# A change to a kernel

A Trainium2 kernel in raw Bass. Each change is traced through the code before it is run; then its result is given, and at the end why.

## The inputs

The reference program's inputs, by name, type and shape:

~~~text
x: float32 [3125, 256]
src: int32 [103125]
dst: int32 [103125]
L0_gnn_Wq: float32 [256, 256]
L0_gnn_Wk: float32 [256, 256]
L0_gnn_Wv: float32 [256, 256]
L0_gnn_ln_g: float32 [256]
L0_gnn_ln_b: float32 [256]
L0_gnn_W1: float32 [256, 1024]
L0_gnn_b1: float32 [1024]
L0_gnn_alpha: float32 [1024]
L0_gnn_W2: float32 [1024, 256]
L0_gnn_b2: float32 [256]
L0_mix_Wqkv: float32 [768, 256]
L0_mix_bqkv: float32 [768]
L0_mix_Wproj: float32 [256, 256]
L0_mix_bproj: float32 [256]
L0_mix_temperature: float32 [1, 8, 1, 1]
L0_ffn_Wr: float32 [256, 8]
L0_ffn_br: float32 [8]
L0_ffn_ln_g: float32 [8, 256]
L0_ffn_ln_b: float32 [8, 256]
L0_ffn_W1: float32 [8, 256, 1024]
L0_ffn_b1: float32 [8, 1024]
L0_ffn_W2: float32 [8, 1024, 256]
L0_ffn_b2: float32 [8, 256]
~~~

## The kernel

This version passes the check below. Parts that the changes do not touch are left out, as marked.

~~~python
from contextlib import ExitStack
import numpy as np
import concourse.bass as bass
from concourse import mybir
F32 = mybir.dt.float32
BF16 = mybir.dt.bfloat16
I32 = mybir.dt.int32
ALU = mybir.AluOpType
ACT = mybir.ActivationFunctionType
AX = mybir.AxisListType
ds = bass.ds
N = 3125
F = 256
FC = F // 128
TP = 125
NT = N // TP
U = 5
HG = 4
DG = F // HG
HM = 8
DM = F // HM
NPAIR = DM * (DM - 1) // 2
PB = 124
NPB = NPAIR // PB
V1 = DM + 1
EDGES = 2 * 50000 + N
# ... lines 27 to 33 left out
L = 8
NB = -(-EDGES // L)
NBP = -(-NB // 128)
TILES = -(-(NB - 1 + N) // 128)
N_STEPS = TILES + NT - 1
# ... lines 39 to 42 left out
AHEAD = 4
# ... lines 44 to 48 left out
HW = HM // 2 * V1
# ... lines 50 to 56 left out
NMT = (2 * N + NEX * (MT - 1)) // MT
# ... lines 58 to 61 left out
SCALE = float(DM) ** 0.25
# ... lines 63 to 74 left out
def bcast(ap, *shape):
    return ap.broadcast_to(list(shape))
# ... lines 77 to 103 left out
    def sb(self, name, shape, dt=F32):
        return self.stack.enter_context(self.nc.sbuf_tensor(name, list(shape), dt))
# ... lines 106 to 125 left out
def stage_project(nc, a, t):
    R = 3
# ... lines 128 to 131 left out
    with Memory(nc) as s:
# ... lines 133 to 153 left out
        before, last_tile = s.sb("before", [NT, TILES]), s.sb("last_tile", [NT, 3])
# ... lines 155 to 165 left out
        xn_ready, turned, xnT_ready, kv_made, kv_ready, q_made, q_ready = (
            s.sem("p_" + n) for n in ("xn", "turned", "xnT", "kv_made", "kv", "q_made", "q"))
# ... lines 168 to 176 left out
        def load_x(eng, part):
            at = slice(PARTS[part], PARTS[part + 1])
            for part_rows in (slice(0, WIDE), slice(WIDE, TP)):
                eng.dma_start(t.x_all[part_rows, at, :], a["x"].rearrange("(t p) f -> p t f", p=TP)[part_rows, at, :]
                              ).then_inc(x_in[part], 16)
        def store(eng, table, u, tile, done):
            for part in (slice(0, WIDE), slice(WIDE, TP)):
                eng.dma_start(table[u * TP + part.start:u * TP + part.stop, :], tile[u % R][part, :]).then_inc(done[u % R], 16)
        @block.sync
        def _(sp):
# ... lines 187 to 195 left out
            for at, name, pad, part in zip(edges, ("src", "dst"), (1, 0), (3, 4)):
                rest = EDGES - full * C
                whole, after = (a[name][first:first + n * C].rearrange("(p c) -> p c", c=C) for first, n in ((0, full), (C, full - 1)))
                for rows_ in (slice(0, WIDE), slice(WIDE, full)):
# ... lines 200 to 209 left out
            for u in range(NT):
# ... lines 211 to 214 left out
                if u == 0:
                    sp.wait_ge(fills_ready, 1)
                    sp.dma_start(t.q_tab[N:N + 128, :], zero[:, :]).then_inc(fixed_out, 16)
# ... lines 218 to 241 left out
        def _(dve):
# ... lines 243 to 247 left out
            def spread_of(g):
                at = slice(GROUPS[g], GROUPS[g + 1])
                dve.wait_ge(stats_done, GROUPS[g + 1])
                finish_stats(dve, order, st[:, at, :], mean[:, at], var[:, at], tmp[:, :, at]).then_inc(var_ready, 1)
            def inverse_of(g):
                at = slice(GROUPS[g], GROUPS[g + 1])
# ... lines 254 to 280 left out
            def numbers():
                dve.wait_ge(small_in, 8 * 16)
                order(dve.tensor_scalar(t.pcol[:, :], t.pcol[:, :], -float(1 + N), None, ALU.add))
                order(dve.scalar_tensor_tensor(blk[:, :], bcast(t.pcol[:, :], 128, NBP), float(NBP), blk[:, :], ALU.mult, ALU.add))
# ... lines 285 to 292 left out
            def ends():
                order(dve.tensor_copy(past_at[:, :], split(edges[1])[:, 1:, 0]))
                order(dve.scalar_tensor_tensor(past_at[:, :], past_at[:, :], 1.0, blk[:, :], ALU.add, ALU.add))
                order(dve.tensor_copy(step_to[:, :, 2 * T3C:].bitcast(F32), past_at[:, :].unsqueeze(2)))
# ... lines 297 to 309 left out
            def within_row():
                dve.wait_ge(fine_made, 1)
                order(dve.tensor_scalar(fine_le[:, :], fine_ps, own_thr[0:TILES, :], None, ALU.is_le))
                dve.tensor_reduce(fine[:, :], fine_le[:, :], AX.X, ALU.add).then_inc(fine_ready, 1)
# ... lines 314 to 321 left out
            def windows_passed():
                dve.wait_ge(firsts, 1)
                order(dve.tensor_scalar(before[:, :], win_ps, win_end[:, :], None, ALU.is_lt))
                order(dve.tensor_reduce(last_tile[:, 0:1], before[:, :], AX.X, ALU.add))
# ... lines 326 to 391 left out
        def _(act):
# ... lines 393 to 395 left out
            def root(g):
                at = slice(GROUPS[g], GROUPS[g + 1])
                act.wait_ge(var_ready, g + 1)
                act.activation(std[:, at], var[:, at], ACT.Sqrt).then_inc(std_ready, 1)
            def keep_q(u):
# ... lines 401 to 403 left out
                act.activation(q_t[j][0:TP, :], q_ps[u % 2][:, 0:F], ACT.Copy).then_inc(q_ready, 1)
            def keep_late(i):
                what, b, c = banks[i]
                act.wait_ge(late_turned, i + 1)
                if what == "mix":
                    to, src = t.w_late[:, b, c * 384:(c + 1) * 384], late_ps[:, 0:384]
                else:
                    to, src = t.wproj[:, b, :], late_ps[:, 0:F]
                act.activation(to, src, ACT.Copy).then_inc(late_kept, 1)
            def load_late(u):
# ... lines 414 to 423 left out
                elif u == 7:
                    act.dma_start(x.pair4[:, :], a["c_pair4"]).then_inc(x.c_in, 16)
                    act.dma_start(x.pairT[:, :, :], a["c_pairT"]).then_inc(x.c_in, 16)
# ... lines 427 to 433 left out
            for u in range(NT):
                load_late(u)
                act.wait_ge(turned, u + 1)
                act.activation(t.xnT[:, u, :], turn_ps[u % 2][:, :, :].rearrange("p k n -> p (k n)"), ACT.Copy).then_inc(xnT_ready, 1)
# ... lines 438 to 450 left out
        def _(pe):
            def turn(u):
                pe.wait_ge(xn_ready, u + 1)
                wait(pe, xnT_ready, u - 1)
                for k in range(FC):
                    last = pe.transpose(turn_ps[u % 2][:, k, :], xn_t[u % R][0:TP, k * 128:(k + 1) * 128], t.ident[0:TP, 0:TP])
                last.then_inc(turned, 1)
            def turn_late(i):
# ... lines 459 to 462 left out
                for j, o in enumerate(MIX_BLOCKS[c] if what == "mix" else range(2)):
                    last = pe.transpose(late_ps[:, j * 128:(j + 1) * 128], (wst if what == "mix" else wpst)[:, o, b * 128:(b + 1) * 128],
                                        t.ident[:, :])
                last.then_inc(late_turned, 1)
# ... lines 467 to 497 left out
class Unit:
    def __init__(self, s, name, scratch, turn_ps, arrived, src, grow, factor):
        self.arrived, self.src, self.grow, self.factor, self.turn_ps = arrived, src, grow, factor, turn_ps
        self.sq, self.nrm, self.unit, self.rest, self.parts, self.turned_parts = scratch
# ... lines 502 to 505 left out
    def scratch(s):
        return [[s.sb(f"u_{name}{j}", shape, dt) for j in range(2)] for name, shape, dt in (
            ("sq", [TP, F], F32), ("nrm", [TP, 5, HM], F32), ("unit", [TP, F], F32), ("rest", [TP, F], F32),
            ("parts", [TP, HM, 3, DM], BF16), ("T", [3 * DM, HM, 128], BF16))]
    def heads(self, ap):
        return ap.rearrange("p (h d) -> p h d", h=HM)
# ... lines 512 to 514 left out
    def dve_sum(self, dve, u):
        dve.wait_ge(self.order, u * 3 + 1)
        dve.tensor_reduce(self.nrm[u % 2][:, 0, :], self.heads(self.sq[u % 2][:, :]), AX.X, ALU.add).then_inc(self.order, 1)
# ... lines 518 to 521 left out
    def act_root(self, act, u):
# ... lines 523 to 525 left out
        act.activation(self.nrm[u % 2][:, 3, :], self.nrm[u % 2][:, 2, :], ACT.Exp, scale=-0.5).then_inc(self.rooted, 1)
# ... lines 527 to 529 left out
    def dve_scale(self, dve, u):
        dve.wait_ge(self.order, u * 3 + 3)
        dve.tensor_tensor(self.heads(self.unit[u % 2][:, :]), self.heads(self.src(u)),
                          bcast(self.nrm[u % 2][:, 4, :].unsqueeze(2), TP, HM, DM), ALU.mult).then_inc(self.scaled, 1)
    def act_round(self, act, u):
        act.wait_ge(self.scaled, u + 1)
        act.activation(self.parts[u % 2][:, :, 0, :], self.heads(self.unit[u % 2][:, :]), ACT.Copy).then_inc(self.rounded, 1)
    def dve_rest(self, dve, u):
        dve.wait_ge(self.rounded, u + 1)
        dve.tensor_tensor(self.heads(self.rest[u % 2][:, :]), self.heads(self.unit[u % 2][:, :]), self.parts[u % 2][:, :, 0, :],
                          ALU.subtract).then_inc(self.rest_ready, 1)
    def act_middle(self, act, u):
        act.wait_ge(self.rest_ready, u + 1)
        act.activation(self.parts[u % 2][:, :, 1, :], self.heads(self.rest[u % 2][:, :]), ACT.Copy).then_inc(self.middle, 1)
# ... lines 544 to 547 left out
    def pe_turn(self, pe, u, identb):
        pe.wait_ge(self.split, u + 1)
        wait(pe, self.ready, u)
        for h in range(HM):
# ... lines 552 to 554 left out
    def act_turn_out(self, act, u):
        act.wait_ge(self.turned, u + 1)
        act.activation(self.turned_parts[u % 2][:, :, 0:TP], self.turn_ps[:, :, 0:TP], ACT.Copy).then_inc(self.ready, 1)
def load_step(eng, table, s, most):
    return eng.value_load(table[0:1, ds(s, 1)], min_val=0, max_val=most)
def micro_steps(n, c):
# ... lines 561 to 564 left out
    out = [("coef", 0, i - COEF_MICRO - KEEP)] if i < COEF_MICRO + KEEP + HM + 2 else []
# ... lines 566 to 571 left out
def stage_edges_and_mix(nc, a, t):
    x = t.mix
    with Memory(nc) as s:
# ... lines 575 to 586 left out
        own = s.sb("own", [128, L, HG])
# ... lines 588 to 590 left out
        act_sum = s.sb("act_sum", [128, HG * (DG + 1)])
        part = [s.sb(f"part{i}", [128, HG * (DG + 1)]) for i in range(3)]
        xn_flat, taken = t.xn_buf[:, :, :].rearrange("p t f -> p (t f)"), [9 * F]
        def spare(parts, *shape):
            at, size = taken[0], int(np.prod(shape))
            taken[0] += size
            flat = xn_flat[0:parts, at:at + size]
            names = "abc"[:len(shape)]
            return flat if len(shape) == 1 else flat.rearrange(f"p ({' '.join(names)}) -> p {' '.join(names)}", **dict(zip(names[1:], shape[1:])))
        kv = [spare(TP, 2 * F) for j in range(2)]
        qT = [spare(128, 2, FC, TP) for j in range(2)]
        yT = [spare(128, FC, TP) for j in range(2)]
        biased = spare(TP, F)
        x_tile = [spare(TP, F) for j in range(2)]
        ksq = [s.sb(f"ksq{j}", [TP, F]) for j in range(2)]
        level_flat = kv[0][0:1, :]
# ... lines 607 to 613 stand in the diff
        inv = s.sb("y_inv", [128, FC, TP])
        tile_banks = [s.ps(f"tile_bank{i}", [128, 512]) for i in range(2)]
        bank_t = s.ps("bank_t", [128, 512])
        turn_ps = bank_t[0:3 * DM, :].bitcast(BF16).rearrange("p (h n) -> p h n", h=HM)
        bank_f, bank_g, bank_l, bank_o, bank_f2 = (s.ps(n, [128, 512]) for n in ("bank_f", "bank_g", "bank_l", "bank_o", "bank_f2"))
        q_ps = [b[:, 0:F] for b in tile_banks]
        where_ps, local_ps = ([tile_banks[(n + 1 - AHEAD) % 2][:, at:at + size] for n in range(2)]
                              for at, size in ((F, 2 * L + 1), (F + 64, 128)))
# ... lines 622 to 631 stand in the diff
        qf_ps = [b[0:PB, 0:NPB * TP].rearrange("p (b n) -> p b n", b=NPB) for b in (bank_f, bank_f2)]
        y_banks = (bank_g, bank_o)
        y_ps, norm_ps = ([b[:, at:at + FC * TP].rearrange("p (k n) -> p k n", k=FC) for b in y_banks] for at in (0, FC * TP))
        qT_ps = bank_l[:, 0:FC * TP].rearrange("p (k n) -> p k n", k=FC)
        out_ps = bank_l[0:TP, FC * TP:FC * TP + F]
        blocks_in, q_in, landed, part_out = (x.blocks_in, s.sems("q_win_in", 3), s.gather_sems("landed", 8),
                                             s.sems("part_out", 3))
        compared, found, idx_ready, spread_ready, find_read, placed, gap_ready, places, w_ready = (
            s.sem("e_" + n) for n in ("compared", "found", "idx", "spread", "find_read", "placed", "gap", "places", "w_ps"))
        q_ready, q_read, reduced, scored, top_ready, less_ready, exp_ready, val_ready, act_val_ready, folded, folding, sum_ready, part_ready, carrier = (
            s.sem("e_" + n) for n in ("q", "q_read", "reduced", "scored", "top", "less", "exp", "val", "act_val", "folded", "folding", "sum", "part", "carrier"))
        level_split, level_in = s.sem("level_split"), s.sem("level_in")
        c_in, x_in, added, iotas = x.c_in, s.sems("q_x_in", 2), s.sem("added"), s.sem("iotas")
        late_ready, late_read = s.sem("late_ready"), s.sem("late_read")
        ksq_ready, v1_ready, kf_ready, kphi_ready, g_ready, g_kept, g_turned, g_read, slv_ready, slv_read, fixed = (
            s.sem("k_" + n) for n in ("sq", "v1", "f", "phi", "g", "g_kept", "g_turned", "g_read", "slv", "slv_read", "fixed"))
        rs_ready, m_half, m_ready, c_order, coef_ready = (s.sem(n) for n in ("rs_ready", "m_half", "m_ready", "coef_order", "coef_ready"))
        qT_ready, qf_ready, qphi_ready, y_summed, log_ready, inv_ready, y_ready, out_ready, biased_ready = (
            s.sem("q_" + n) for n in ("T2", "f", "phi", "sum", "log", "inv", "y", "out", "biased"))
        scratch = Unit.scratch(s)
        k_ = Unit(s, "mk", scratch, turn_ps, lambda eng, u: eng.wait_ge(late_read, u * 2 + 1), lambda u: kv[u % 2][:, 0:F], 1.0,
# ... lines 653 to 668 left out
        def _(sp):
# ... lines 670 to 672 left out
            def load_q(n):
                wait(sp, q_ready, n - 2)
                first = load_step(sp, t.first_node, n, N - 1)
# ... lines 676 to 695 left out
        def _(dve):
# ... lines 697 to 701 left out
            def times_q(n, half):
                at = slice(half * L // 2, (half + 1) * L // 2)
                dve.wait_ge(landed[n % RING * 2 + half], 16 * (L // 2) * (n // RING + 1))
# ... lines 705 to 707 left out
                wait(dve, reduced, 2 * n + half - 1)
                dve.tensor_tensor(prod[half][:, :, :], ring[:, n % RING, at, 0:F], bcast(q_ps[n % 2].unsqueeze(1), 128, L // 2, F),
                                  ALU.mult).then_inc(q_read, 1)
            def add_up(n, half):
                at = slice(half * L // 2, (half + 1) * L // 2)
                dve.wait_ge(q_read, 2 * n + half + 1)
                wait(dve, scored, n)
                dve.tensor_reduce(score[:, at, :], prod[half][:, :, :].rearrange("p s (h d) -> p s h d", h=HG), AX.X, ALU.add
                                  ).then_inc(reduced, 1)
            def keep_own(n):
# ... lines 718 to 720 left out
                dve.scalar_tensor_tensor(own[:, :, :], bcast(foreign[n % 6][:, :].unsqueeze(2), 128, L, HG), DROP, score[:, :, :],
                                         ALU.mult, ALU.add).then_inc(scored, 1)
            def top(n):
                dve.wait_ge(scored, n + 1)
                dve.tensor_reduce(t.m_all[:, n, :], own[:, :, :].rearrange("p s h -> p h s"), AX.X, ALU.max).then_inc(top_ready, 1)
            def less_top(n):
                dve.wait_ge(top_ready, n + 1)
                wait(dve, exp_ready, n - 1)
                dve.tensor_tensor(less[n % 2][:, :, :], own[:, :, :], bcast(t.m_all[:, n, :].unsqueeze(1), 128, L, HG),
                                  ALU.subtract).then_inc(less_ready, 1)
            def weigh(n):
                dve.wait_ge(w_ready, n + 1)
                dve.tensor_tensor(val[n % 2][:, :, :, 0:DG],
                                  ring[:, n % RING, 0:L // 2, F:2 * F].rearrange("p s (h d) -> p s h d", h=HG),
                                  bcast(w_ps[n % 2].unsqueeze(3), 128, L // 2, HG, DG), ALU.mult).then_inc(val_ready, 1)
# ... lines 736 to 744 left out
            def sum_act(n):
                dve.wait_ge(act_val_ready, n + 1)
                wait(dve, folded, n)
                dve.tensor_reduce(act_sum[:, :], act_val[n % 2][:, :, :, :].rearrange("p h d s -> p (h d) s"), AX.X, ALU.add
# ... lines 749 to 755 left out
            def late(u, kind):
                dve.wait_ge(late_ready, u * 2 + kind + 1)
                if kind == 0:
                    wait(dve, k_.rounded, u - 1)
                    dve.tensor_tensor(kv[u % 2], late_ps, t.late_bias[:, 0:2 * F], ALU.add).then_inc(late_read, 1)
                else:
                    dve.tensor_tensor(t.x_all[:, u, :], late_ps[:, 0:F], t.late_bias[:, 2 * F:3 * F], ALU.add).then_inc(late_read, 1)
            def unit_first(unit, u, k):
                if u + 1 < NT and k == 0:
                    unit.dve_square(dve, u + 1)
                elif u + 1 < NT and k == 2:
                    unit.dve_grow(dve, u + 1)
            def unit_then(unit, u, k):
                if u + 1 < NT and k == 0:
                    unit.dve_sum(dve, u + 1)
                elif u + 1 < NT and k == 4:
                    unit.dve_rest(dve, u + 1)
                elif u + 1 < NT and k == 6:
                    unit.dve_last(dve, u + 1)
            def unit_last(unit, u, k):
                if u + 1 < NT and k == 0:
                    unit.dve_floor(dve, u + 1)
                elif u + 1 < NT and k == 2:
                    unit.dve_scale(dve, u + 1)
            def add_sums(u, kind):
                parts = 1 if kind == 2 else 128
                dve.wait_ge(slv_ready, u * 3 + kind + 1)
                wait(dve, slv_read, u * 3 + kind)
                at = x.slv_acc[0:parts, kind, :, :]
                dve.tensor_tensor(at, at, slv_ps[0:parts, :, :], ALU.add).then_inc(slv_read, 1)
            def k_sums(u, k):
                if u >= 0 and k in (2, 4, 6):
                    add_sums(u, k // 2 - 1)
                if k in (3, 6) and u + 2 < NT:
                    late(u + 2, k // 3 - 1)
            coef_order = Order(dve, c_order)
            def coef(h):
                if h == -1:
                    dve.wait_ge(g_turned, 3)
# ... lines 795 to 805 stand in the diff
                    coef_order(dve.tensor_tensor(x.g_acc[:, h, :, :], x.g_acc[:, h, :, :], rs_ps[h % 2], ALU.subtract))
                    dve.tensor_scalar(x.g_acc[:, h, :, :], x.g_acc[:, h, :, :], 0.25, None, ALU.mult).then_inc(m_half, 1)
                elif h == HM + 1:
                    dve.wait_ge(m_ready, HM)
                    for h in range(HM):
                        at, half, own = slice(32 * (h % 4), 32 * (h % 4) + 32), h // 4, h % 4
                        for kind, (to, cols) in enumerate(((x.coef_v, slice(1, V1)), (x.coef_n, slice(0, 1)))):
                            mine = slice(own * V1 + cols.start, own * V1 + cols.stop)
                            square, linear, m = (x.slv_acc[at, 0, half, mine], x.slv_acc[at, 1, half, mine], m_ps[at, half, cols])
                            if kind == 1:
                                square, linear, m = (bcast(ap, DM, DM) for ap in (square, linear, m))
                            col = (own + 2 * kind) % 4
                            dve.scalar_tensor_tensor(to[at, 0, half, col, :], square, 0.5, m, ALU.mult, ALU.subtract)
                            dve.tensor_scalar(to[at, 1, half, col, :], linear, SCALE ** 2, None, ALU.mult)
                    last = x.slv_acc[0:1, 2, :, :].rearrange("p a (h e) -> p a h e", h=HM // 2)
                    for half in range(2):
                        dve.tensor_scalar(level[:, 0, half, :, :], last[:, half, :, 1:V1], SCALE ** 4, None, ALU.mult)
                        for own in (0, 2):
                            to = level[:, 1, half, 2 - own:4 - own, :]
                            coef_order(dve.tensor_scalar(to, bcast(last[:, half, own:own + 2, 0:1], 1, 2, DM), SCALE ** 4, None, ALU.mult))
                    for i in range(3):
                        coef_order(dve.tensor_copy(level_row[i], level_flat))
                        if i < 2:
                            coef_order(dve.tensor_tensor(level_flat, level_flat, level_row[i], ALU.subtract))
                    dve.sem_inc(level_split, 1)
                    sums = x.g_acc[:, :, :, :].rearrange("p h b e -> p (h b) e")
                    dve.tensor_copy(x.g_norm[:, :, :, :].rearrange("p h b e -> p (h b) e"), bcast(sums[:, :, 0:1], PB, HM * NPB, DM)
# ... lines 833 to 844 left out
            def mix(n, c, stretch):
                for kind, u, k in micro_steps(n, c):
                    unit = q_ if kind == "q" else k_
                    if kind in "kq" and stretch == 0:
                        unit_first(unit, u, k)
                    elif kind in "kq" and stretch == 1:
                        unit_then(unit, u, k)
                    elif kind in "kq":
                        unit_last(unit, u, k)
# ... lines 854 to 856 left out
                        coef(k)
                    elif kind == "q" and k == 4 and u > 0 and stretch == 0:
                        add_bias(u - 1)
                    elif kind == "q" and k == 4 and u > 0 and stretch == 2:
                        onto_x(u - 1)
                    elif kind == "q" and k == 1 and u > 0 and stretch == 0:
                        divide(u - 1)
                    elif kind == "end" and k == 1 and stretch == 0:
                        divide(NT - 1)
                    elif kind == "end" and k == 3 and stretch == 0:
                        add_bias(NT - 1)
                    elif kind == "end" and k == 3 and stretch == 2:
                        onto_x(NT - 1)
            dve.memset(x.k_factor[:, :], SCALE)
            dve.memset(beside[:, :], 1.0).then_inc(iotas, 1)
            dve.wait_ge(iotas, 1)
# ... lines 873 to 881 stand in the diff
            dve.tensor_scalar(off_by[:, 1, :], t.iota[0:1, :], -1.0, None, ALU.mult).then_inc(iotas, 1)
            dve.wait_ge(c_in, 8 * 16)
            dve.tensor_scalar(less_place[:, :], t.iota[:, 0:TILES], -128.0, t.pcol[:, :], ALU.mult, ALU.subtract).then_inc(places, 1)
            for n in range(AHEAD + 1):
                compare(n)
            dve.tensor_copy(x.level_at[:, :].rearrange("p (j n) -> p j n", j=4), bcast(x.level_own[:, :].unsqueeze(2), 12, 4, TP)
                            ).then_inc(fixed, 1)
            dve.tensor_scalar(x.q_factor[:, :], x.q_factor[:, :], SCALE * SCALE, None, ALU.mult).then_inc(fixed, 1)
            for kind in range(2):
                late(0, kind)
            dve.wait_ge(fixed, 2)
            for n in range(TILES + 1):
                now, old = n < TILES, n > 0
                mix(n, 0, 0)
                if now:
                    times_q(n, 0)
# ... lines 898 to 932 left out
        def _(act):
            act.preload_act_table_set("natural_log_exp_and_others")
            def settle(n):
                act.wait_ge(found, n + 1)
                act.activation(t.nneg[:, n + 1:n + 2], where_ps[n % 2][:, 2 * L:2 * L + 1], ACT.Identity, bias=less_place[:, n:n + 1]).then_inc(placed, 1)
                act.activation(idx[n % 6][:, :], where_ps[n % 2][:, 0:L], ACT.Copy).then_inc(idx_ready, 1)
# ... lines 939 to 942 left out
                act.activation(spread[n % 6][:, :], gap[n % 2][:, :], ACT.Relu, scale=-1.0, bias=t.ones[:, 0:1]).then_inc(spread_ready, 1)
            def exps(n):
                act.wait_ge(less_ready, n + 1)
                act.wait_ge(q_ready, min(n + 2, TILES))
                act.activation(w_ps[n % 2], less[n % 2][:, 0:L // 2, :], ACT.Exp, scale=1.0 / float(F) ** 0.5).then_inc(w_ready, 1)
                wait(act, folded, n - 1)
                act.activation(val[n % 2][:, :, :, DG], less[n % 2][:, 0:L // 2, :], ACT.Exp, scale=1.0 / float(F) ** 0.5)
                act.activation(act_val[n % 2][:, :, DG, :], less[n % 2][:, L // 2:, :].rearrange("p s h -> p h s"), ACT.Exp,
                               scale=1.0 / float(F) ** 0.5).then_inc(exp_ready, 1)
            def weigh_slot(n, e):
                act.wait_ge(exp_ready, n + 1)
                act.wait_ge(landed[n % RING * 2 + 1], 16 * (L // 2) * (n // RING + 1))
                for h in range(HG):
                    one = act.activation(act_val[n % 2][:, h, 0:DG, e - L // 2], ring[:, n % RING, e, F + h * DG:F + (h + 1) * DG], ACT.Copy,
                                         scale=act_val[n % 2][:, h, DG, e - L // 2:e - L // 2 + 1])
# ... lines 958 to 962 left out
            def unit_steps(unit, u, k):
                if u + 1 < NT and k == 1:
                    unit.act_root(act, u + 1)
                elif u + 1 < NT and k == 3:
                    if unit is k_:
                        act.wait_ge(late_read, (u + 1) * 2 + 1)
                        act.activation(v1[(u + 1) % 2][:, :, 1:V1], kv[(u + 1) % 2][:, F:2 * F].rearrange("p (h d) -> p h d", h=HM),
                                       ACT.Copy, scale=1.0 / N).then_inc(v1_ready, 1)
                    unit.act_round(act, u + 1)
                    if unit is k_:
                        act.activation(ksq[(u + 1) % 2][:, :], k_.unit[(u + 1) % 2][:, :], ACT.Square).then_inc(ksq_ready, 1)
                elif u + 1 < NT and k == 5:
                    unit.act_middle(act, u + 1)
                elif u + 1 < NT and k == 8:
                    unit.act_turn_out(act, u + 1)
                    if unit is q_:
                        act.activation(qT[(u + 1) % 2][:, 0, :, :], qT_ps, ACT.Square)
                        act.activation(qT[(u + 1) % 2][:, 1, :, :], qT_ps, ACT.Copy).then_inc(qT_ready, 1)
            def mix_first(n, c):
                for kind, u, k in micro_steps(n, c):
                    if kind == "k" and u >= 0 and k < HM:
                        act.wait_ge(kf_ready, u * HM + k + 1)
# ... lines 985 to 992 stand in the diff
                    elif kind == "q" and u < 0 and k == 8:
                        act.wait_ge(level_split, 1)
                        for i in range(3):
                            act.dma_start(x.level_3[4 * i:4 * i + 4, :], level_row[i].rearrange("p (j n) -> p j n", j=4)).then_inc(level_in, 16)
            def invert(u):
                act.wait_ge(y_summed, u + 1)
                wait(act, y_ready, u)
                for to, of in ((slice(0, 64), slice(64, 128)), (slice(64, 128), slice(0, 64))):
                    act.activation(inv[to, :, :], norm_ps[u % 2][of, :, :], ACT.Ln).then_inc(log_ready, 1)
                act.wait_ge(log_ready, 2 * u + 2)
                act.activation(inv[:, :, :], inv[:, :, :], ACT.Exp, scale=-1.0).then_inc(inv_ready, 1)
            def mix_last(n, c):
                for kind, u, k in micro_steps(n, c):
                    if kind in "kq":
                        unit_steps(q_ if kind == "q" else k_, u, k)
                    if kind == "q" and k == 0 and u > 0:
# ... lines 1009 to 1031 left out
        def _(pe):
# ... lines 1033 to 1041 left out
                pe.wait_ge(spread_ready, n + 1)
                wait(pe, q_read, 2 * n - 2)
                wait(pe, val_ready, n - 2)
                pe.matmul(q_ps[n % 2], spread[n % 6][:, :], q_win[n % 3][:, :], start=True, stop=True).then_inc(q_ready, 1)
            def late(u, kind):
                wait(pe, late_read, u * 2 + kind)
                cols = slice(0, 2 * F) if kind == 0 else slice(2 * F, 3 * F)
                for b in range(FC):
                    mm = pe.matmul(late_ps[:, 0:cols.stop - cols.start], t.xnT[:, u, b * TP:(b + 1) * TP], t.w_late[:, b, cols],
                                   start=(b == 0), stop=(b == FC - 1))
                mm.then_inc(late_ready, 1)
            def sums(u, kind):
                parts = 1 if kind == 2 else 128
                for half in range(2):
                    lhsT = (t.ones[0:TP, 0:1] if kind == 2 else
                            (ksq[u % 2] if kind == 0 else k_.unit[u % 2])[:, half * 128:(half + 1) * 128])
# ... lines 1058 to 1063 stand in the diff
                    pe.wait_ge(ksq_ready, u + 1)
                    pe.wait_ge(v1_ready, u + 1)
                if u >= 0 and k < HM:
                    wait(pe, kphi_ready, u * HM + k)
                    pe.matmul(kf_ps, k_.turned_parts[u % 2][:, k, 0:TP], x.pair3[:, :], start=True, stop=True).then_inc(kf_ready, 1)
            def k_last(u, k):
                if u >= 0 and k > 0:
                    h = k - 1
# ... lines 1072 to 1083 stand in the diff
                if k == 7 and u + 1 < NT:
                    wait(pe, slv_read, 3 * (u + 1))
                    k_.pe_turn(pe, u + 1, t.identb).then_inc(k_.turned, 1)
# ... lines 1087 to 1097 stand in the diff
                        pe.wait_ge(slv_read, 3 * NT)
                        pe.wait_ge(g_read, 1)
                    else:
                        pe.wait_ge(m_half, h)
                    for b in range(NPB):
                        mm = pe.matmul(rs_ps[h % 2][:, b, :], x.pair4[at, b * PB:(b + 1) * PB], x.slv_acc[at, 0, h // 4, cols],
                                       start=True, stop=True)
                    mm.then_inc(rs_ready, 1)
                if 0 < h <= HM:
                    h -= 1
                    pe.wait_ge(m_half, h + 1)
                    at = slice(32 * (h % 4), 32 * (h % 4) + 32)
                    for b in range(NPB):
                        mm = pe.matmul(m_ps[at, h // 4, :], x.pairT[:, b, :], x.g_acc[:, h, b, :], start=(b == 0), stop=(b == NPB - 1))
                    mm.then_inc(m_ready, 1)
            def turn(u):
                wait(pe, biased_ready, u - 1)
                for b in range(FC):
                    pe.transpose(qT_ps[:, b, :], q_.unit[u % 2][:, b * 128:(b + 1) * 128], t.ident[0:TP, 0:TP])
# ... lines 1117 to 1123 left out
            def q_first(u, k):
# ... lines 1125 to 1127 left out
                if u >= 0 and k < HM:
                    for b in range(NPB):
                        mm = pe.matmul(qf_ps[k % 2][:, b, :], x.pair3[:, b * PB:(b + 1) * PB], q_.turned_parts[u % 2][:, k, 0:TP],
                                       start=True, stop=True)
                    mm.then_inc(qf_ready, 1)
            def q_last(u, k):
                if u >= 0 and k == 1:
# ... lines 1135 to 1137 left out
                    pe.matmul(y_banks[u % 2][:, 0:4 * TP], x.level_3[:, :], x.level_at[:, :], start=True, stop=False, skip_group_check=True)
                    for to, coef in ((y_ps[u % 2], x.coef_v), (norm_ps[u % 2], x.coef_n)):
                        for half in range(2):
                            for kind in range(2):
                                pe.matmul(to[:, half, :], coef[:, kind, half, :, :].rearrange("p h d -> p (h d)"), qT[u % 2][:, kind, half, :],
                                          start=False, stop=False, skip_group_check=True)
                if u >= 0 and k > 0:
                    h = k - 1
                    at, beyond = (slice(32 * own, 32 * own + 32) for own in (h % 4, (h + 2) % 4))
                    pe.wait_ge(qphi_ready, u * HM + h + 1)
                    for b in range(NPB):
                        pe.matmul(y_ps[u % 2][at, h // 4, :], x.g_acc[:, h, b, 1:V1], phi_q[h % 2][:, b, :], start=False,
                                  stop=(b == NPB - 1), skip_group_check=True)
                        mm = pe.matmul(norm_ps[u % 2][beyond, h // 4, :], x.g_norm[:, h, b, :], phi_q[h % 2][:, b, :], start=False,
                                       stop=(b == NPB - 1), skip_group_check=True)
                    if h == HM - 1:
                        mm.then_inc(y_summed, 1)
                if k == 2 and u > 0:
                    project(u - 1)
                if k == 7 and u + 1 < NT:
                    turn(u + 1)
            def mix_first(n, c):
                for kind, u, k in micro_steps(n, c):
                    if kind == "k":
                        k_first(u, k)
                    elif kind == "coef":
                        coef(k)
                    elif kind == "q":
                        q_first(u, k)
            def mix_last(n, c):
                for kind, u, k in micro_steps(n, c):
                    if kind == "k":
                        k_last(u, k)
                    elif kind == "q":
# ... lines 1172 to 1182 stand in the diff
            pe.wait_ge(find_read, AHEAD)
            q_of_rows(0)
            for n in range(TILES + 1):
                for c in range(4):
                    mix_first(n, c)
                    if c == 1 and n + 1 < TILES:
                        q_of_rows(n + 1)
                    if c == 1 and n + AHEAD < TILES:
                        find(n + AHEAD)
                    mix_last(n, c)
def stage_merge(nc, a, t):
    MR = 8
    FD = HG * (DG + 1)
    RUN = 6
    assert N_STEPS % RUN == 0
    with Memory(nc) as s:
# ... lines 1199 to 1204 left out
        same = s.sb("m_same", [TILES, 2])
# ... lines 1206 to 1234 left out
        def _(sp):
# ... lines 1236 to 1249 left out
            for n in range(MR, N_STEPS):
# ... lines 1251 to 1253 left out
                if n >= 20 and n % 12 == 8 and n < 20 + 12 * 2 * U:
                    i = (n - 20) // 12
                    at, part = slice(i // 2 * U, (i // 2 + 1) * U), (slice(0, WIDE), slice(WIDE, TP))[i % 2]
                    sp.dma_start(t.xn_all[part, at, :], xn_rows[part, at, :]).then_inc(f.xn_in, 16)
            sp.wait_ge(f.zeros_ready, 1)
            sp.dma_start(t.x_sum[1 + N:, :], f.zeros[:, :]).then_inc(f.zero_out, 16)
        @block.tensor
        def _(pe):
# ... lines 1262 to 1280 left out
            for h in range(HG):
                to = w_ps[:, h * N_STEPS:(h + 1) * N_STEPS] if h < 3 else m_ps[:, 0:N_STEPS]
                mm = pe.matmul(to, run[:, h, :], chosen[:, :], start=True, stop=True)
# ... lines 1284 to 1291 left out
        def _(act):
            act.preload_act_table(ACT.Exp)
            act.wait_ge(nought_ready, 1)
            act.activation(t.acc[:, :, :].rearrange("p t f -> p (t f)"), bcast(nought[:, :], TP, NT * FD), ACT.Copy).then_inc(cleared, 1)
            act.wait_ge(less_ready, 1)
            act.activation(run[:, :, :], run[:, :, :], ACT.Exp, scale=-1.0 / float(F) ** 0.5).then_inc(exp_ready, 1)
            act.wait_ge(w_turned, 1)
            act.activation(weights[:, :, 0:3].rearrange("p n h -> p h n"), w_ps[:, 0:3 * N_STEPS].rearrange("p (h n) -> p h n", h=3),
                           ACT.Copy)
            act.activation(weights[:, :, 3], m_ps[:, 0:N_STEPS], ACT.Copy).then_inc(w_ready, 1)
            def mark(n):
# ... lines 1303 to 1306 left out
                act.activation(hot[n % 4][:, :], away[n % 2][:, :], ACT.Relu, scale=-1.0, bias=t.ones[:, 0:1]).then_inc(hot_ready, 1)
# ... lines 1308 to 1311 left out
        def _(pool):
            pool.memset(t.ffn.zeros[:, :], 0.0).then_inc(t.ffn.zeros_ready, 1)
            pool.wait_ge(w_ready, 1)
            for n in range(N_STEPS):
                pool.wait_ge(load_in[n % MR], 16 * (n // MR + 1))
                wait(pool, step_ready, n - 2)
                pool.tensor_tensor(scaled[n % 3][:, :].rearrange("p (h d) -> p h d", h=HG),
                                   loaded[:, n % MR, :].rearrange("p (h d) -> p h d", h=HG),
                                   bcast(weights[:, n, :].unsqueeze(2), 128, HG, DG + 1), ALU.mult).then_inc(scaled_ready, 1)
        @block.vector
        def _(dve):
# ... lines 1323 to 1337 left out
            for i, at in ((2, 0), (3, 128)):
                order(dve.tensor_scalar(ends[:, i, :], bcast(pen[:, at:at + 1], TILES, HG), same[:, 1:2], None, ALU.add))
            order(dve.memset(carry[:, :, :], -BIG))
            dve.tensor_copy(pen4[:, :, :], bcast(pen[:, 0:128].unsqueeze(1), TILES, HG, 128))
# ... lines 1342 to 1402 left out
def stage_graph_ffn(nc, a, t):
    with Memory(nc) as s:
# ... lines 1405 to 1455 left out
        def _(dve):
# ... lines 1457 to 1469 left out
            def body(at):
                norm, end, ffn, make, route = at(2), at(-2), at(0), at(-4), at(-5)
                after, weigh, residual, join_x = at(-1), at(5), at(3), at(-3)
                if ffn:
                    u, j, _ = ffn
                    dve.wait_ge(biased, u + 1)
                    dve.scalar_tensor_tensor(low[:, :, :], hid[j][:, :, :], 0.0, bcast(cols[:, 1, :].unsqueeze(2), 128, HB, TP),
# ... lines 1477 to 1572 left out
        def _(act):
# ... lines 1574 to 1579 left out
            def body(at):
                if at(-5):
                    u, j, _ = at(-5)
                    act.wait_ge(z_turned, u + 1)
                    act.activation(zT[:, :, :], z_ps[:, :, :], ACT.Copy).then_inc(zT_ready, 1)
                if at(4):
                    u, j, _ = at(4)
                    act.wait_ge(den_inv, u + 1)
                    for h in range(HG):
                        one = act.activation(branch[j][:, h * DG:(h + 1) * DG], t.acc[:, u, h * (DG + 1):h * (DG + 1) + DG], ACT.Copy,
                                             scale=den[j][:, 1, h:h + 1])
# ... lines 1591 to 1598 left out
                if at(2):
                    u, j, _ = at(2)
                    act.wait_ge(r1_turned, u + 1)
                    act.activation(r1T[:, :, :], r1_ps[:, :, :], ACT.Copy).then_inc(r1T_ready, 1)
# ... lines 1603 to 1659 left out
def stage_experts(nc, a, t, out):
    with Memory(nc) as m:
# ... lines 1662 to 1672 left out
        with Memory(nc) as s:
# ... lines 1674 to 1733 left out
            def _(act):
# ... lines 1735 to 1738 left out
                for part in range(U):
                    act.wait_ge(hi_ready, part + 1)
                    for u in range(part * CT, (part + 1) * CT):
                        for c in range(2):
                            one = act.activation(put[:, c, u, 1, :], hot_hi[:, c, u, :], ACT.Copy, scale=weight[:, c, u:u + 1])
                    one.then_inc(weight_put, 1)
            @block.vector
            def _(dve):
                order = Order(dve, dve_order)
                L = t.logits
                full = (TP, NT, NEX)
                from_end = bcast(t.iota[0:TP, NEX:0:-1].unsqueeze(1), *full)
                def choose(c, values):
                    order(dve.tensor_reduce(best[:, c, :], values[:, :, :], AX.X, ALU.max))
                    order(dve.tensor_tensor(top[:, :, :], values[:, :, :], bcast(best[:, c, :].unsqueeze(2), *full), ALU.is_equal))
                    order(dve.tensor_tensor(top[:, :, :], top[:, :, :], from_end, ALU.mult))
                    order(dve.tensor_reduce(first[:, :], top[:, :, :], AX.X, ALU.max))
                    order(dve.tensor_tensor(pick[:, c, :, :], top[:, :, :], bcast(first[:, :].unsqueeze(2), *full), ALU.is_equal))
# ... lines 1757 to 1784 left out
                order(dve.tensor_tensor(at[:, :, :], at[:, :, :], bcast(size[:, 3, :].unsqueeze(2), TP, NEX, NT), ALU.add))
# ... lines 1786 to 1788 left out
                order(dve.tensor_reduce(pos_f[:, :, :], prod[:, :, :, :], AX.X, ALU.add))
# ... lines 1790 to 1794 left out
                def tiles():
                    order(dve.tensor_tensor(past[:, :, :], bcast(size[0:1, 2, :].unsqueeze(1), 1, NMT, NEX),
                                            bcast(tile_at[:, :].unsqueeze(2), 1, NMT, NEX), ALU.is_le))
                    order(dve.tensor_reduce(tile_f[:, 0, :], past[:, :, :], AX.X, ALU.add))
# ... lines 1799 to 1801 left out
                for part in range(U):
                    at_ = slice(part * CT, (part + 1) * CT)
                    dve.tensor_tensor(hot_hi[:, :, at_, :], bcast(t.iota[0:TP, 0:HALVES].unsqueeze(1).unsqueeze(1), TP, 2, CT, HALVES),
                                      bcast(hi[:, :, at_].unsqueeze(3), TP, 2, CT, HALVES), ALU.is_equal).then_inc(hi_ready, 1)
                    dve.wait_ge(hi_ready, part + 1)
                    for c in range(2):
                        dve.tensor_tensor(put[:, c, at_, 0, :], hot_hi[:, c, at_, :], bcast(node[:, at_].unsqueeze(2), TP, CT, HALVES),
                                          ALU.mult).then_inc(node_put, 1)
                    dve.tensor_tensor(hot_lo[:, :, at_, :], bcast(t.iota[0:TP, :].unsqueeze(1).unsqueeze(1), TP, 2, CT, 128),
                                      bcast(lo[:, :, at_].unsqueeze(3), TP, 2, CT, 128), ALU.is_equal).then_inc(lo_ready, 1)
# ... lines 1812 to 1822 left out
                order(dve.scalar_tensor_tensor(found[:, 1, :], inv_ps[:, 0, :], 0.0, bcast(unused[:, :], 128, HALVES), ALU.is_equal,
# ... lines 1824 to 1826 left out
                order(dve.tensor_copy(share[:, :, :], inv_ps[:, 1, :].unsqueeze(2)))
        with Memory(nc) as s:
# ... lines 1829 to 1855 left out
            def _(sp):
# ... lines 1857 to 1866 left out
                sp.dma_start(out[:, :].rearrange("(p c) f -> p (c f)", p=TP), t.x_sum[1:1 + N, :].rearrange("(p c) f -> p (c f)", p=TP)
# ... lines 1868 to 1917 left out
            def _(act):
                act.preload_act_table(ACT.Gelu)
                def second(n, j, i):
# ... lines 1921 to 1923 left out
                    act.activation(now2[j % 2][:, :, :].rearrange("p b f -> p (b f)"), w2[:, ex, :, :].rearrange("p b f -> p (b f)"),
                                   ACT.Copy).then_inc(now2_ready, 1)
# ... lines 1926 to 1974 left out
def mix_memory(m):
    x = Shared()
    x.pair3 = m.sb("pair3", [3 * DM, NPAIR], BF16)
    x.pair4 = m.sb("pair4", [128, NPAIR])
    x.pairT = m.sb("pairT", [PB, NPB, DM])
    x.g_acc = m.sb("g_acc", [PB, HM, NPB, V1])
    x.slv_acc = m.sb("slv_acc", [128, 3, 2, HW])
    x.coef_v, x.coef_n = (m.sb(n, [128, 2, 2, HM // 2, DM]) for n in ("coef_v", "coef_n"))
    x.g_norm = m.sb("g_norm", [PB, HM, NPB, DM])
    x.level_own = m.sb("level_own", [12, 4])
    x.level_at, x.level_3 = m.sb("level_at", [12, 4 * TP], BF16), m.sb("level_3", [12, 128], BF16)
    x.k_factor, x.q_factor = m.sb("k_factor", [TP, HM]), m.sb("q_factor", [TP, HM])
# ... lines 1987 to 1990 left out
def load_blocks(sp, t, n):
    to, loaded = t.mix.blocks[n % (AHEAD + 1)], t.mix.blocks_in[n % (AHEAD + 1)]
    first = load_step(sp, t.first_block, n, NB - 1)
    sp.dma_start(to[1:128, :], t.t3[ds(first, 127), :]).then_inc(loaded, 16)
    sp.dma_start(to[0:1, :], t.t3[ds(first + T3R, 1), :]).then_inc(loaded, 16)
def build(nc, a, out):
# ... lines 1997 to 1999 left out
    t.kv_tab, t.q_tab, t.xn_dram = dram("kv_tab", (N, 2 * F)), dram("q_tab", (N + 128, F)), dram("xn_dram", (N, F))
    t.t3 = dram("t3", (T3R + 128 * NBP, T3W), BF16)
    t.parts = dram("parts", (TILES * 128, HG * (DG + 1)))
    t.rows = dram("rows", (N, F))
    t.x_sum = dram("x_sum", (1 + N + 128, F))
# ... lines 2005 to 2040 left out
def constants():
    f32 = np.float32
    i, j = np.triu_indices(DM, 1)
    pair = np.zeros((DM, NPAIR), f32)
    pair[i, np.arange(NPAIR)] = 1
    pair[j, np.arange(NPAIR)] = 1
# ... lines 2047 to 2052 left out
    return {
        "c_ident": np.eye(128, dtype=f32), "c_identb": np.eye(128).astype(low.dtype),
        "c_iota": np.arange(N, dtype=f32)[None, :],
# ... lines 2056 to 2060 left out
        "c_pairT": np.ascontiguousarray(pair.T.reshape(NPB, PB, DM).transpose(1, 0, 2)),
        "c_before": np.tri(NEX, k=-1, dtype=f32).reshape(1, -1), "c_keep": keep.reshape(1, -1),
        "c_tri": np.triu(np.ones((TP, TP), f32), 1), "c_unused": (1 + N + np.arange(128)).astype(f32)[:, None],
        "c_tile_at": (np.arange(NMT) * MT).astype(f32)[None, :],
    }
def kernel(**inputs):
# ... lines 2067 to 2072 left out
    out = nc.dram_tensor("out", (N, F), F32, kind="ExternalOutput").ap()
# ... lines 2074 to 2076 left out
~~~

## The check

Each version is built for the chip and then run in the instruction-level simulator with its race detector on. The run must end, and the outputs must be finite and agree with the reference within bounds. A version can fail by a data race, a semaphore race, a deadlock, NaN or inf, wrong values, a read of memory that it has not written, or a refusal by the build. The simulator fills memory that was never written with NaN and refuses most reads of bytes that still belong to an earlier tile.

## Change 1, to the kernel above

~~~diff
--- before.py
+++ after.py
@@ -607,7 +607,6 @@
         level = level_flat.rearrange("p (w a h d) -> p w a h d", w=2, a=2, h=HM // 2)
         level_row = [ap.bitcast(BF16) for ap in (kv[1][0:1, 0:F], kv[1][0:1, F:2 * F], ksq[0][0:1, :])]
         v1 = [s.sb(f"v1{j}", [TP, HM, V1]) for j in range(2)]
-        one_col = s.sb("one_col", [TP, DM + 1])
         phi = [s.sb("phi0", [128, NPB * TP])[:, :], spare(128, NPB * TP)]
         phi_k = [p[0:TP, 0:NPAIR] for p in phi]
         phi_q = [p[0:PB, :].rearrange("p (b n) -> p b n", b=NPB) for p in phi]
@@ -622,10 +621,13 @@
         w_ps = [tile_banks[(n + 1) % 2][:, F + 192:F + 192 + L // 2 * HG].rearrange("p (s h) -> p s h", h=HG) for n in range(2)]
         kf_ps = bank_f[0:TP, 0:NPAIR]
         gT_ps = [b[:, 0:NPAIR] for b in (bank_g, bank_o)]
-        normT_ps = bank_f2[:, 0:NPAIR]
+        gram_ps = bank_f2[:, 0:2 * 128].rearrange("p (a n) -> p a n", a=2)
+        pair_sum_ps = [b[0:PB, :].rearrange("p (b h d) -> p h b d", h=HM // 2, b=NPB) for b in (bank_g, bank_o)]
+        pair_sum = [kv[i][0:PB, :].rearrange("p (h b d) -> p h b d", h=HM // 2, b=NPB) for i in range(2)]
         slv_ps = bank_t[:, 0:2 * HW].rearrange("p (a e) -> p a e", a=2)
-        kept = [p[:, 0:NPAIR] for p in (*phi, qT[1].rearrange("p a k n -> p (a k n)"))]
-        turned_ps = [b[0:PB, :].rearrange("p (b m) -> p b m", b=NPB) for b in (bank_f, bank_l, bank_g)]
+        kept = [p[:, 0:NPAIR] for p in phi]
+        gram = qT[1].rearrange("p a k n -> p (a k n)")[:, 0:2 * 128].rearrange("p (a n) -> p a n", a=2)
+        turned_ps = [b[0:PB, :].rearrange("p (b m) -> p b m", b=NPB) for b in (bank_f, bank_l)]
         late_ps = bank_l[0:TP, :]
         rs_ps = [b[0:PB, 0:NPB * V1].rearrange("p (b e) -> p b e", b=NPB) for b in (bank_f, bank_f2)]
         m_ps = bank_g[:, 0:2 * V1].rearrange("p (a e) -> p a e", a=2)
@@ -795,11 +797,10 @@
                     for half in range(2):
                         coef_order(dve.tensor_copy(x.g_acc[:, 4 * half:4 * half + 4, :, 1:V1].rearrange("p h b e -> p b h e"),
                                                    turned_ps[half].rearrange("p b (h e) -> p b h e", e=DM)))
-                    norms = turned_ps[2].rearrange("p b (o e) -> p b o e", e=DM)
                     for half in range(2):
-                        for own in (0, 2):
-                            coef_order(dve.tensor_copy(x.g_acc[:, 4 * half + own:4 * half + own + 2, :, 0].rearrange("p h b -> p b h"),
-                                                       norms[:, :, 2 - own:4 - own, half]))
+                        coef_order(dve.tensor_tensor(pair_sum[half], pair_sum_ps[half],
+                                                     bcast(x.pairT[:, :, :].unsqueeze(1), PB, HM // 2, NPB, DM), ALU.mult))
+                        coef_order(dve.tensor_reduce(x.g_acc[:, 4 * half:4 * half + 4, :, 0], pair_sum[half], AX.X, ALU.add))
                     dve.sem_inc(g_read, 1)
                 elif 0 <= h < HM:
                     dve.wait_ge(rs_ready, h + 1)
@@ -873,9 +874,7 @@
             dve.memset(beside[0:1, :], 0.0).then_inc(iotas, 1)
             for j in range(2):
                 dve.memset(v1[j][:, :, 0:1], 1.0 / N)
-            dve.memset(one_col[:, :], 0.0).then_inc(iotas, 1)
-            dve.wait_ge(iotas, 3)
-            dve.memset(one_col[:, 1:2], 1.0 / N).then_inc(iotas, 1)
+            dve.memset(gram, 0.0).then_inc(iotas, 1)
             dve.memset(t.nneg[:, 0:1], 1.0).then_inc(iotas, 1)
             dve.memset(t.nneg[:, TILES + 1:], 1.0).then_inc(iotas, 1)
             dve.memset(off_by[:, 0, :], 1.0).then_inc(iotas, 1)
@@ -985,8 +984,11 @@
                         act.activation(phi_k[k % 2], kf_ps, ACT.Square).then_inc(kphi_ready, 1)
                     elif kind == "coef" and k == -KEEP:
                         act.wait_ge(g_ready, NT * HM)
-                        for to, sums in zip(kept, (*gT_ps, normT_ps)):
+                        for to, sums in zip(kept, gT_ps):
                             act.activation(to, sums, ACT.Copy).then_inc(g_kept, 1)
+                        for own in range(HM // 2):
+                            at = slice(32 * own, 32 * own + 32)
+                            act.activation(gram[at, :, at], gram_ps[at, :, at], ACT.Copy, scale=1.0 / N).then_inc(g_kept, 1)
                     elif kind == "q" and u >= 0 and k < HM:
                         act.wait_ge(qf_ready, u * HM + k + 1)
                         act.activation(phi_q[k % 2], qf_ps[k % 2], ACT.Square).then_inc(qphi_ready, 1)
@@ -1058,6 +1060,10 @@
                     mm = pe.matmul(slv_ps[0:parts, half, :], lhsT, v1[u % 2][:, 4 * half:4 * half + 4, :].rearrange("p h e -> p (h e)"),
                                    start=True, stop=True)
                 mm.then_inc(slv_ready, 1)
+            def gram_sums(u, half):
+                at = slice(half * 128, (half + 1) * 128)
+                pe.matmul(gram_ps[:, half, :], k_.unit[u % 2][:, at], k_.unit[u % 2][:, at], start=False, stop=(u == NT - 1),
+                          skip_group_check=True)
             def k_first(u, k):
                 if u >= 0 and k == 0:
                     pe.wait_ge(k_.ready, u + 1)
@@ -1072,12 +1078,12 @@
                     if h in (0, 2, 4):
                         wait(pe, slv_read, u * 3 + h // 2)
                         sums(u, h // 2)
+                    elif h in (1, 3):
+                        gram_sums(u, h // 2)
                     pe.wait_ge(kphi_ready, u * HM + h + 1)
                     half, own = divmod(h, 4)
-                    at, beyond = (slice(32 * o, 32 * o + 32) for o in (own, (own + 2) % 4))
-                    last = u == NT - 1
-                    pe.matmul(gT_ps[half][at, :], v1[u % 2][:, h, 1:V1], phi_k[h % 2], start=False, stop=last, skip_group_check=True)
-                    pe.matmul(normT_ps[beyond, :], one_col[:, 1 - half:1 - half + DM], phi_k[h % 2], start=False, stop=last,
+                    at = slice(32 * own, 32 * own + 32)
+                    pe.matmul(gT_ps[half][at, :], v1[u % 2][:, h, 1:V1], phi_k[h % 2], start=False, stop=(u == NT - 1),
                               skip_group_check=True).then_inc(g_ready, 1)
                 if k in (2, 5) and u + 2 < NT:
                     late(u + 2, k // 3)
@@ -1087,11 +1093,17 @@
             def coef(h):
                 if h == 1 - KEEP:
                     wait(pe, late_read, 2 * NT)
-                    for i in range(3):
-                        pe.wait_ge(g_kept, i + 1 if i < 2 else 3)
+                    for i in range(2):
+                        pe.wait_ge(g_kept, i + 1)
                         for b in range(NPB):
                             mm = pe.transpose(turned_ps[i][:, b, :], kept[i][:, b * PB:(b + 1) * PB], t.ident[:, :])
                         mm.then_inc(g_turned, 1)
+                    pe.wait_ge(g_kept, 2 + HM // 2)
+                    for half in range(2):
+                        for b in range(NPB):
+                            mm = pe.matmul(pair_sum_ps[half][:, :, b, :], x.pair4[:, b * PB:(b + 1) * PB],
+                                           gram[:, half, :].rearrange("p (h d) -> p h d", h=HM // 2), start=True, stop=True)
+                    mm.then_inc(g_turned, 1)
                 elif 0 <= h < HM:
                     at, cols = slice(32 * (h % 4), 32 * (h % 4) + 32), slice((h % 4) * V1, (h % 4 + 1) * V1)
                     if h == 0:
@@ -1172,11 +1184,11 @@
                         q_last(u, k)
                     elif kind == "end" and k == 2:
                         project(NT - 1)
-            pe.wait_ge(iotas, 8)
+            pe.wait_ge(iotas, 7)
             for n in range(AHEAD):
                 find(n)
             pe.wait_ge(fixed, 2)
-            for sums_ps in (*gT_ps, normT_ps):
+            for sums_ps in (*gT_ps, bank_f2[:, 0:NPAIR]):
                 pe.matmul(sums_ps, beside[0:1, :], x.pair3[0:1, :], start=True, stop=False, skip_group_check=True)
             for kind in range(2):
                 late(0, kind)
~~~

### Trace

1. The diff, hunk by hunk.
 - Buffers: `one_col` goes.
 - Views: `normT_ps` is replaced by `gram_ps` (bank_f2, columns 0:256, viewed 2x128). `pair_sum_ps` is added on bank_g and bank_o, `pair_sum` on `kv[0]` and `kv[1]`, and `gram` on `qT[1]` columns 0:256. `kept` and `turned_ps` shrink to two entries.
 - DVE `coef(-1)`: the copy of norms becomes a multiply by `x.pairT` and a reduce into `x.g_acc[..., 0]`.
 - DVE start: the two `one_col` memsets and `wait_ge(iotas, 3)` go; `memset(gram, 0.0)` enters.
 - ACT `-KEEP`: two `kept` copies, then four scaled diagonal copies, each incrementing `g_kept`.
 - PE: `gram_sums` is added and called at h 1 and 3. The normT matmul goes and `g_ready` moves to the gT matmul.
 - PE `coef(1-KEEP)`: two transposed groups, then eight matmuls with `x.pair4`.
 - PE start: `iotas` 8 becomes 7, and bank_f2 is still zeroed.

2. Is the arithmetic the same? Column 0 of `g_acc` used to hold (1/N)·sum of phi, with phi = (k_i+k_j)². Now G = sum of k kᵀ per half, scaled by `1.0 / N`. Only the 32x32 diagonal blocks are copied, and the rest of `gram` is zero. `x.pair4[:, b*PB:...]` is [128, 124]. Its fill is not printed, but `coef` already uses each 32-row slice of it as a pair matrix on one head's squares. The product for head own, column d, is G[i,d]+G[j,d]. Multiplying by `pairT` keeps d=i and d=j, and the reduce gives G_ii+G_ij+G_ji+G_jj. That equals the old sum. Without the zeros the other three heads would leak in, so the memset matters.

3. Shapes. `pair_sum_ps` views 512 columns as (b h d) = 4·4·32. `[:, :, b, :]` is [124,4,32], contiguous 128 columns at 128b. The right operand `gram[:, half, :]` is [128,4,32], and the contraction covers 128 rows. `pair_sum` is `kv[i][0:124, 0:512]` as (h b d). The broadcast of `pairT` is [124,4,4,32]. The reduce writes [124,4,4]. The multiply has one PSUM input and one SBUF input, both starting at partition 0. The ACT copies start at partitions 0, 32, 64 and 96 on both sides. Each operand fits its engine.

4. Accumulation in bank_f2. The initial matmul onto `bank_f2[:, 0:NPAIR]` with start=True clears the bank's bits and then writes columns 0:496 on all 128 partitions with zeros (`beside[0:1, :]` is 0.0). Every later `gram_sums` has start=False, so it adds. The Trainium skill's PSUM page says a matmul without first_mm accumulates where the bit is set. Could another start=True hit bank_f2 during the k loop? `kf_ps` is bank_f, `late_ps` is bank_l, and `slv_ps` is bank_t. `rs_ps[1]` comes at coef h ≥ 0, and `qf_ps[1]` comes with the q units. Neither falls between the first and last gram sum.

5. The `iotas` count. Old increments: beside 1, beside row 2, one_col 3, one_col column 4, nneg 5 and 6, off_by 7 and 8. New: 1, 2, gram 3, nneg 4 and 5, off_by 6 and 7. PE waits 7, so it is met and covers the gram memset. The removed wait at 3 ordered two writes to `one_col`, which no longer exists. Waits on `iotas` by other engines in unprinted lines cannot be seen.

6. `g_ready`. One increment per h before and after: 25·8 = 200, and ACT waits `NT * HM`. Does 200 cover the gram sums, which increment nothing? For u=24 they are issued at k=2 (h=1) and k=4 (h=3), before the h=7 matmul that raises 200. The skill's tensor page states that MATMULs complete in program order, so the ACT reads of `gram_ps` and `gT_ps` come after every sum.

7. Reads of `k_.unit` by `gram_sums`. At u=0, h=1 runs in `k_last` with k=2; at k=0 PE already waited `k_.ready` 1 and `ksq_ready` 1. ACT made ksq from unit after `scaled`, so the bytes are there.
 The reuse: `dve_scale(u+2)` overwrites `unit[u%2]`. Formerly the last PE read was `sums(u, 1)` at h=2; now it is gram half 1 at h=3. For u=10, DVE runs `add_sums(10, 2)` at k=6, waiting `slv_ready` 33. PE raises 33 at h=4, after the gram read at h=3. `dve_scale(12)` is issued on DVE in trip 11 at k=2, later. For u=24, `add_sums(24, 2)` waits 75. The shared scratch is next written by q units, whose position in `micro_steps` is partly unprinted; being the work that follows k, their DVE writes follow that wait.

8. `g_kept`: ACT raises 1 and 2 from the kept copies, then 3 to 6 from own 0 to 3. PE waits 1, 2, then `2 + HM // 2` = 6. `g_turned`: two from transposes and one after the eight matmuls, giving 3, as `dve.wait_ge(g_turned, 3)` asks. PE waits only for ACT here and ACT for earlier PE work, so no cycle appears.

9. Banks in `coef`. Could PE overwrite bank_g or bank_o while ACT still reads gT? The wait for 6 comes after both kept copies on ACT's strict FIFO. The transposes use bank_f and bank_l; bank_l is guarded by `late_read` 2·NT. DVE reads g and o after `g_turned` 3. The next writer of bank_f2 is `rs_ps`, and of bank_g `m_ps`; PE waits `g_read` 1 at h=0, raised after the ordered reduces. Four start=True matmuls in one bank clear bits but leave data, and nothing is added afterwards.

10. Bytes of `gram`. The memset comes from DVE at the start, earlier than the old first use of `qT[1]`. Does it meet another user? Columns are 9·256 + 1024 + 500 = 3828 to 4084 of `xn_flat`, disjoint from kv (2304 to 3328) and every later spare. ACT's first q write into `qT[1]` is at q u=0, k=8. The preceding q u=-1 step needs `level_split`, which DVE raises after `m_ready`, long after the PE read. ACT's diagonal writes follow the memset through PE's `iotas` wait and `g_ready`. The previous stage's use of `xn_buf` is left out; `kv[0]` from the same region is also written early by `late(0, 0)`.

11. Bytes of `pair_sum` on `kv`. Earlier readers are DVE itself and the ACT v1 copies. PE waits `v1_ready` 25 before the sums that lead to `g_turned` 3, so ACT is done. `level_flat` and `level_row` are written by DVE at HM+1, behind `coef_order` steps. `x.pairT` and `x.pair4` arrive under `c_in`: DVE waits 8·16 at its start and PE waits `fixed` after that.

12. Weighing. No fault appears in the printed lines. The riskiest new access is the later read of `k_.unit` at h=3 without its own semaphore; `sums(u, 2)` at h=4 with DVE's `wait_ge(slv_ready, u * 3 + kind + 1)` closes it. What remains uncertain is the unprinted earlier use of `xn_buf` and any hidden `iotas` wait. The forecast is a pass.

Verdict before the run: it passes the check (chance of passing: 86 in 100).

### Result

The version passed the check. It also gave the right result on a Trainium2 chip.

## Why change 1 passed

A near version failed with a data race:

~~~text
PsumBankConflict: PSUM bank conflict (core 0): PE WRITE(bank_g) and the earlier PE WRITE(bank_g) both use PSUM bank 4, partitions 0-31, and nothing orders them: the earlier instruction is PE instruction #1398 and engine PE is only synchronized with PE instructions through #1386. PSUM collision: two Tensor Engine matmuls from different row tiles (stationary operands at SBUF partitions 0 and 32, tiling mode 32x128) write the same PSUM bank quadrant (partitions 0-123 and 0-123) without ordering. The PE array runs different row tiles of one tiling mode concurrently; on trn2 this is NRT error 1004 (PSUM_COLLISION) at 4 or more fp32 columns per matmul and silently wrong sums at 1-2 columns.
[cut]
~~~

From that version to this one (the hunks that bear on the fault; 2 others are left out):

~~~diff
--- before.py
+++ after.py
@@ -875,4 +875,5 @@
             for j in range(2):
                 dve.memset(v1[j][:, :, 0:1], 1.0 / N)
+            dve.memset(gram, 0.0).then_inc(iotas, 1)
             dve.memset(t.nneg[:, 0:1], 1.0).then_inc(iotas, 1)
             dve.memset(t.nneg[:, TILES + 1:], 1.0).then_inc(iotas, 1)
@@ -986,5 +987,7 @@
                         for to, sums in zip(kept, gT_ps):
                             act.activation(to, sums, ACT.Copy).then_inc(g_kept, 1)
-                        act.activation(gram, gram_ps, ACT.Copy, scale=1.0 / N).then_inc(g_kept, 1)
+                        for own in range(HM // 2):
+                            at = slice(32 * own, 32 * own + 32)
+                            act.activation(gram[at, :, at], gram_ps[at, :, at], ACT.Copy, scale=1.0 / N).then_inc(g_kept, 1)
                     elif kind == "q" and u >= 0 and k < HM:
                         act.wait_ge(qf_ready, u * HM + k + 1)
@@ -1096,11 +1099,9 @@
                             mm = pe.transpose(turned_ps[i][:, b, :], kept[i][:, b * PB:(b + 1) * PB], t.ident[:, :])
                         mm.then_inc(g_turned, 1)
-                    pe.wait_ge(g_kept, 3)
+                    pe.wait_ge(g_kept, 2 + HM // 2)
                     for half in range(2):
-                        for own in range(HM // 2):
-                            at = slice(32 * own, 32 * own + 32)
-                            for b in range(NPB):
-                                mm = pe.matmul(pair_sum_ps[half][:, own, b, :], x.pair4[at, b * PB:(b + 1) * PB], gram[at, half, at],
-                                               start=True, stop=True)
+                        for b in range(NPB):
+                            mm = pe.matmul(pair_sum_ps[half][:, :, b, :], x.pair4[:, b * PB:(b + 1) * PB],
+                                           gram[:, half, :].rearrange("p (h d) -> p h d", h=HM // 2), start=True, stop=True)
                     mm.then_inc(g_turned, 1)
                 elif 0 <= h < HM:
~~~

The easiest break is PE's eight pair-sum matmuls, four into bank_g and four into bank_o with no wait between them. They hold because each contracts over all 128 rows: `x.pair4[:, b*PB:(b+1)*PB]` against `gram[:, half, :]`, so no matmul sits in a 32-row tile.

The near version looped over `own` with `x.pair4[at, ...]` and `gram[at, half, at]`. Its stationary operands started at partitions 0, 32, 64 and 96, and all wrote `pair_sum_ps[half]`, one bank. The message reports that: row tiles at partitions 0 and 32, mode 32x128, bank_g, nothing ordering them. The pair is likely a matmul of `own` 0 and one of `own` 1.

Deciding rule, in the message and the Trainium skill's PSUM page: different row tiles may not write one bank at the same time, and software must order them. PE program order is not enough.

Full-height contraction would mix the four heads. `dve.memset(gram, 0.0)` and the four diagonal ACT copies keep the off-diagonal blocks zero, and `pe.wait_ge(g_kept, 2 + HM // 2)` waits for all four.

`rs_ps` matmuls also use 32-row tiles, but alternate banks and, from h = 1 on, wait `m_half`. Each near matmul wrote 32 columns, so error 1004 is expected there; no chip run of that version is shown.

The trace in hindsight. Steps 2 and 3 decided it: the zero off-diagonal blocks and a contraction over 128 rows. They were read as arithmetic and shape only; the row-tile hazard that this form avoids was never raised, and step 12 named the `k_.unit` reuse as riskiest instead. One sentence is false: step 8 says that PE waits only for ACT there, but the same branch opens with `wait(pe, late_read, 2 * NT)`, a wait on DVE. DVE raises that count while it handles the last `late` call, at u = 22 of the k loop, so the step's conclusion of no cycle stands. Recounted: `iotas` 7, `g_ready` 200, `g_kept` 6, `g_turned` 3, `gram` at 3828 to 4084. Steps 2, 5, 7 and 10 leaned on unprinted lines: the fill of pair4, other `iotas` waits, the order in `micro_steps`, and the previous use of `xn_buf`. The pass settles these for the checker, and the right result on the chip supports it for that run.

To carry over. When small matmuls are added whose stationary operands start at different 32-row partitions, check whether they write one PSUM bank without a wait between them; if they are merged into one full-height matmul, check that the off-diagonal blocks are zeroed and the zeroing is ordered first.
